# A change to a kernel

A Trainium2 kernel in raw Bass. Each change is traced through the code before it is run; then its result is given, and at the end why.

## The inputs

From the reference program:

~~~python
kernel_name = 'mk_macaron_d1_jaxref_r8_3f3598'
~~~

The reference program's inputs, by name, type and shape:

~~~text
L0_attn_x: float32 [2, 1024, 128]
L0_attn_q_w1: float32 [128, 128]
L0_attn_q_b1: float32 [128]
L0_attn_q_w2: float32 [128, 128]
L0_attn_q_b2: float32 [128]
L0_attn_k_w1: float32 [128, 128]
L0_attn_k_b1: float32 [128]
L0_attn_k_w2: float32 [128, 128]
L0_attn_k_b2: float32 [128]
L0_attn_v_w: float32 [128, 128]
L0_attn_v_b: float32 [128]
L0_attn_g_w: float32 [128, 128]
L0_attn_g_b: float32 [128]
L0_attn_p_w: float32 [128, 128]
L0_attn_p_b: float32 [128]
L0_ffn_cn_w1: float32 [128, 128]
L0_ffn_cn_b1: float32 [128]
L0_ffn_cn_w2: float32 [128, 64]
L0_ffn_cn_b2: float32 [64]
L0_ffn_cn_w3: float32 [64, 32]
L0_ffn_cn_b3: float32 [32]
L0_ffn_cn_w4: float32 [32, 1]
L0_ffn_cn_b4: float32 [1]
L0_ffn_gc_w1: float32 [128, 64]
L0_ffn_gc_b1: float32 [64]
L0_ffn_gc_w2: float32 [64, 32]
L0_ffn_gc_b2: float32 [32]
L0_ffn_gc_w3: float32 [32, 1]
L0_ffn_gc_b3: float32 [1]
L0_ffn_adaptive_range: float32 [1]
~~~

## The kernel

This version passes the check below.

~~~python
import concourse.bass as bass
import concourse.mybir as mybir
from concourse.alu_op_type import AluOpType as ALU
from contextlib import ExitStack
B, N, D, H = 2, 1024, 128, 16
HD = D // H
SLOTS = B * N // D
T = N // SLOTS
GROUPS, GS = 4, SLOTS // 4
GW = GS * D
CYCLES = 3
ITEMS = CYCLES * GROUPS
SCALE = HD ** -0.5
EPS = 1e-5
EXP_TOP = 2.0 ** 60
BASE_COUPLING = 0.1
EARLY = dict(ident=(0, 128), w1=(128, 256), w1t=(256, 384), vec=(384, 400), sel=(400, 402))
NET = dict(w2=(0, 64), w3=(64, 128), w4=(128, 132), gc1=(132, 196), gc2=(196, 228), gc3=(228, 229))
ATT = dict(q1=(0, 128), k1=(128, 256), v=(256, 384), g=(384, 512), q2=(512, 640), k2=(640, 768),
           p=(768, 896), mask=(896, 1024), ones=(1024, 1152))
C1, C2, PROD, SUM, AB2, TURN2, BASE, DIR, PART, AB3 = 0, 1, 2, 3, 4, 6, 8, 10, 12, 14
VEC = dict(b1=0, b2=1, b3=2, q1=3, k1=4, v=5, b4=6, gc1=7, gc2=8, gc3=9, range=10)
ROWS = dict(g=0, q2=1, k2=2, p=3)
def width(table):
    return max(end for _, end in table.values())
def build(nc, x, early, net, att, rows, out):
    f32, bf16 = mybir.dt.float32, mybir.dt.bfloat16
    ACT = mybir.ActivationFunctionType
    scratch = nc.dram_tensor("x_mid_scratch", (B * N, D), f32).ap()
    with ExitStack() as ctx:
        def sb(name, shape, dt=f32):
            return ctx.enter_context(nc.sbuf_tensor(name, shape, dt))
        def sem(name):
            return ctx.enter_context(nc.semaphore(name))
        early_sb = sb("early_sb", [128, width(EARLY)])
        net_sb = sb("net_sb", [128, width(NET)])
        att_sb = sb("att_sb", [128, width(ATT)])
        rows_sb = sb("rows_sb", [3, 4 * D])
        def E(name):
            return early_sb[:, EARLY[name][0]:EARLY[name][1]]
        def W(name, parts=128):
            return net_sb[0:parts, NET[name][0]:NET[name][1]]
        def A(name):
            return att_sb[:, ATT[name][0]:ATT[name][1]]
        def vec(name, parts=128):
            at = EARLY["vec"][0] + VEC[name]
            return early_sb[0:parts, at:at + 1]
        ident = E("ident")
        derived = sb("derived", [128, 4])
        half_b4, half_gb3, range_07, range_03 = (derived[:, i:i + 1] for i in range(4))
        minus_half = sb("minus_half", [128, GS])
        ones_bf = sb("ones_bf", [128, 128], bf16)
        row_rest = sb("row_rest", [3, 4 * D])
        row_hi = sb("row_hi", [3, 4 * D], bf16)
        row_mid = sb("row_mid", [3, 4 * D], bf16)
        row_lo = sb("row_lo", [3, 4 * D], bf16)
        row_pick = sb("row_pick", [3, 4 * D])
        row_part = sb("row_part", [3, 4 * D])
        bias_rows = sb("bias_rows", [128, 4 * D], bf16)
        x_in = sb("x_in", [128, SLOTS, D])
        x_mid = sb("x_mid", [128, SLOTS, D])
        x_att = sb("x_att", [128, SLOTS, D])
        x_out = sb("x_out", [128, SLOTS, D])
        ln = sb("ln", [128, SLOTS, D])
        tln = sb("tln", [128, SLOTS, D])
        lnT = sb("lnT", [128, SLOTS * D])
        pq = sb("pq", [128, SLOTS, 2, D])
        pre = sb("pre", [128, SLOTS, D])
        rot = sb("rot", [128, SLOTS, D])
        token_sum = sb("token_sum", [128, 2, GROUPS, B])
        stats = sb("stats", [128, 3 * GROUPS, GS, 6])
        moments = sb("moments", [128, 3 * GROUPS, GS, 2])
        small = sb("small", [128, 3 * GROUPS, 4, GS])
        h1 = sb("h1", [128, 2, GW])
        h2 = sb("h2", [128, 2, GW // 2])
        h3 = sb("h3", [128, 2, GW // 4])
        tf = sb("tf", [128, 2 * ITEMS, GS])
        coef = sb("coef", [128, 2, 16, GROUPS, GS])
        gf = sb("gf", [128, 2, 8])
        g2x = sb("g2x", [32, 2, 128])
        alpha = sb("alpha", [128, 2])
        h1q = sb("h1q", [128, B, SLOTS, T])
        h1k = sb("h1k", [128, B, SLOTS, T])
        vT = sb("vT", [128, B, SLOTS, T])
        gate = sb("gate", [128, SLOTS, D])
        qk = sb("qk", [128, 8, GS, D])
        am = sb("am", [128, B, D])
        ai = sb("ai", [128, B, D])
        zr = sb("zr", [128, B, D])
        zi = sb("zi", [128, B, D])
        mix = sb("mix", [128, B, D])
        og = sb("og", [128, H, SLOTS, HD])
        ogT = sb("ogT", [128, H, D])
        bank = [ctx.enter_context(nc.psum_tensor(f"bank{i}", [128, 512], f32)) for i in range(8)]
        trans_ps = bank[0:2]
        pq_ps = bank[2:4]
        l2_ps, l3_ps, l4_ps, gf_ps = bank[4:8]
        soft_ps = bank[2:6] + bank[0:2]
        x_loaded = [sem(f"x_loaded{g}") for g in range(GROUPS)]
        early_loaded, net_loaded, att_loaded, rows_loaded = (
            sem(n) for n in ("early_loaded", "net_loaded", "att_loaded", "rows_loaded"))
        x_mid_stored, x_att_loaded, out_stored = (sem(n) for n in ("x_mid_stored", "x_att_loaded", "out_stored"))
        ones_ready, consts_ready, signs_ready, bias_rows_ready, pool_step, dve_step = (
            sem(n) for n in ("ones_ready", "consts_ready", "signs_ready", "bias_rows_ready", "pool_step", "dve_step"))
        alpha_ready, terms_ready, straight_ready = (sem(n) for n in ("alpha_ready", "terms_ready", "straight_ready"))
        stats_ready, moments_ready, rstd_ready, ln_ready, tln_ready = (
            sem(n) for n in ("stats_ready", "moments_ready", "rstd_ready", "ln_ready", "tln_ready"))
        trans_done, trans_read, pq_done, pq_read = (
            sem(n) for n in ("trans_done", "trans_read", "pq_done", "pq_read"))
        coupling_ready, rot_ready, finish_coef_ready, twisted_ready = (
            sem(n) for n in ("coupling_ready", "rot_ready", "finish_coef_ready", "twisted_ready"))
        pre_ready, l2_done, gelu2_done, l3_done, gelu3_done, l4_done, tanh_done = (
            sem(n) for n in ("pre_ready", "l2_done", "gelu2_done", "l3_done", "gelu3_done", "l4_done", "tanh_done"))
        gf_pe, gf_act, x_mid_ready, x_out_ready = (sem(n) for n in ("gf_pe", "gf_act", "x_mid_ready", "x_out_ready"))
        proj1_done, proj1_read, qk_done, exp_done, clamp_done, log_done, soft_done = (
            sem(n) for n in ("proj1_done", "proj1_read", "qk_done", "exp_done", "clamp_done", "log_done",
                             "soft_done"))
        a_done, am_ready, zsum_done, mix_ready, mixed_done, og_ready, proj_done, x_att_ready = (
            sem(n) for n in ("a_done", "am_ready", "zsum_done", "mix_ready", "mixed_done", "og_ready",
                             "proj_done", "x_att_ready"))
        def use_ln(f, g):
            return 24 * f + (0, 1, 3, 5)[g]
        def use_pre(f, s):
            return 24 * f + ((2, 4, 6, 7)[s] if s < GROUPS else GROUPS + s)
        def use_ln_att(g):
            return 16 + g
        def use_og(hg):
            return 20 + hg
        LN_SRC = [x_in, x_mid, x_att]
        def group(t, g):
            return t[:, GS * g:GS * g + GS]
        block = ctx.enter_context(nc.Block())
        @block.sync
        def _(sp):
            x_v = x.rearrange("(p s) f -> p s f", p=128)
            for g in range(GROUPS):
                sp.dma_start(group(x_in, g), x_v[:, GS * g:GS * g + GS, :]).then_inc(x_loaded[g], 16)
            sp.dma_start(rows_sb[:, :], rows).then_inc(rows_loaded, 16)
            sp.dma_start(att_sb[:, :], att).then_inc(att_loaded, 16)
            s_v = scratch.rearrange("(p s) f -> p s f", p=128)
            for g in range(GROUPS):
                sp.wait_ge(x_mid_ready, g + 1)
                sp.dma_start(s_v[:, GS * g:GS * g + GS, :], group(x_mid, g)).then_inc(x_mid_stored, 16)
            sp.wait_ge(x_mid_stored, 16 * GROUPS)
            for b in range(B):
                sp.dma_start(x_att[T * b:T * b + T, :, :],
                             scratch[N * b:N * b + N, :].rearrange("(h t) f -> t h f", t=T)
                             ).then_inc(x_att_loaded, 16)
            for g in range(GROUPS):
                sp.wait_ge(x_out_ready, g + 1)
                for b in range(B):
                    dst = out[N * b + GS * T * g:N * b + GS * T * (g + 1), :].rearrange("(h t) f -> t h f", t=T)
                    sp.dma_start(dst, x_out[T * b:T * b + T, GS * g:GS * g + GS, :]).then_inc(out_stored, 16)
            sp.wait_ge(out_stored, 16 * GROUPS * B)
        @block.gpsimd
        def _(pool):
            steps = [0]
            def then(ins):
                steps[0] += 1
                ins.then_inc(pool_step, 1)
                pool.wait_ge(pool_step, steps[0])
            def rstd(n):
                mv, o = moments[:, n], small[:, n]
                pool.wait_ge(moments_ready, n + 1)
                nc.gpsimd.tensor_scalar(o[:, 0], mv[:, :, 0], -1.0, 0.0, ALU.mult, ALU.add)
                then(nc.gpsimd.tensor_scalar(o[:, 1], mv[:, :, 1], 1.0, EPS, ALU.mult, ALU.add))
                then(nc.gpsimd.tensor_tensor(o[:, 2], o[:, 1], minus_half[:, :], ALU.pow))
                nc.gpsimd.tensor_tensor(o[:, 3], o[:, 2], o[:, 0], ALU.mult).then_inc(rstd_ready, 1)
            def rotate(f, g):
                pool.wait_ge(coupling_ready, 2 * GROUPS * f + g + 1)
                for j in range(GS):
                    at = GS * g + j
                    last = nc.gpsimd.tensor_scalar(rot[:, at], pq[:, at, 0], coef[:, f, C1, g, j:j + 1],
                                                   -1.0, ALU.mult, ALU.mult)
                then(last)
                nc.gpsimd.tensor_tensor(group(rot, g), group(rot, g), group(pq, g)[:, :, 1],
                                        ALU.add).then_inc(rot_ready, 1)
            def finish_terms(f):
                def rows(first, count=1):
                    return coef[:, f, first:first + count].rearrange("p r g j -> p r (g j)")
                pool.wait_ge(coupling_ready, 2 * GROUPS * (f + 1))
                pool.wait_ge(alpha_ready, f + 1)
                nc.gpsimd.tensor_tensor(rows(PROD), rows(C1), rows(C2), ALU.mult)
                then(nc.gpsimd.tensor_tensor(rows(SUM), rows(C1), rows(C2), ALU.add))
                for row, src, by, plus in ((AB2, PROD, -0.5, 0.5), (AB2 + 1, SUM, 0.5, 0.0),
                                           (TURN2, SUM, -0.5, 0.0), (TURN2 + 1, PROD, -0.5, 0.5)):
                    last = nc.gpsimd.tensor_scalar(rows(row), rows(src), by, plus, ALU.mult, ALU.add)
                then(last)
                nc.gpsimd.tensor_scalar(rows(DIR, 2), rows(TURN2, 2), range_03, 0.0, ALU.mult, ALU.add)
                then(nc.gpsimd.tensor_scalar(rows(BASE, 2), rows(TURN2, 2), alpha[:, f:f + 1], 0.0,
                                             ALU.mult, ALU.add))
                nc.gpsimd.tensor_tensor(rows(BASE, 2), rows(BASE, 2), rows(AB2, 2),
                                        ALU.add).then_inc(terms_ready, 1)
            def scale_twisted(f, g):
                pool.wait_ge(tln_ready, GROUPS * f + g + 1)
                pool.wait_ge(finish_coef_ready, GROUPS * f + g + 1)
                for j in range(GS):
                    t = tln[:, GS * g + j]
                    last = nc.gpsimd.tensor_scalar(t, t, coef[:, f, AB3 + 1, g, j:j + 1], 0.0,
                                                   ALU.mult, ALU.add)
                last.then_inc(twisted_ready, 1)
            nc.gpsimd.memset(minus_half[:, :], -0.5)
            nc.gpsimd.memset(ones_bf[:, :], 1.0).then_inc(ones_ready, 1)
            then(nc.gpsimd.memset(bias_rows[:, :], 0.0))
            for g in range(GROUPS):
                rstd(g)
            pool.wait_ge(rows_loaded, 16)
            pool.wait_ge(early_loaded, 16)
            then(nc.gpsimd.tensor_copy(row_hi[:, :], rows_sb[:, :]))
            then(nc.gpsimd.tensor_tensor(row_rest[:, :], rows_sb[:, :], row_hi[:, :], ALU.subtract))
            then(nc.gpsimd.tensor_copy(row_mid[:, :], row_rest[:, :]))
            then(nc.gpsimd.tensor_tensor(row_rest[:, :], row_rest[:, :], row_mid[:, :], ALU.subtract))
            then(nc.gpsimd.tensor_scalar(row_pick[:, :], row_hi[:, :], ident[0:3, 0:1], 0.0, ALU.mult, ALU.add))
            then(nc.gpsimd.tensor_scalar(row_part[:, :], row_mid[:, :], ident[0:3, 1:2], 0.0, ALU.mult, ALU.add))
            then(nc.gpsimd.tensor_tensor(row_pick[:, :], row_pick[:, :], row_part[:, :], ALU.add))
            then(nc.gpsimd.tensor_scalar(row_part[:, :], row_rest[:, :], ident[0:3, 2:3], 0.0, ALU.mult, ALU.add))
            nc.gpsimd.tensor_tensor(bias_rows[0:3, :], row_pick[:, :], row_part[:, :],
                                    ALU.add).then_inc(bias_rows_ready, 1)
            pool.wait_ge(bias_rows_ready, 1)
            for g in range(GROUPS):
                rotate(0, g)
            finish_terms(0)
            scale_twisted(0, 0)
            for g in range(GROUPS):
                if g + 1 < GROUPS:
                    scale_twisted(0, g + 1)
                rstd(GROUPS + g)
            for g in range(GROUPS):
                rstd(2 * GROUPS + g)
            for g in range(GROUPS):
                rotate(1, g)
            finish_terms(1)
            for g in range(GROUPS):
                scale_twisted(1, g)
        @block.scalar
        def _(act):
            act.dma_start(early_sb[:, :], early).then_inc(early_loaded, 16)
            act.dma_start(net_sb[:, :], net).then_inc(net_loaded, 16)
            nc.scalar.preload_act_table_set("gelu_and_others")
            def take_transposed(use, dst, func=ACT.Identity, bias=0.0):
                act.wait_ge(trans_done, use + 1)
                nc.scalar.activation(dst, trans_ps[use % 2][:, :], func, bias=bias).then_inc(trans_read, 1)
            def gelu1(f, s):
                n = ITEMS * f + s
                if n >= 2:
                    act.wait_ge(l2_done, n - 1)
                take_transposed(use_pre(f, s), h1[:, n % 2], ACT.Gelu, vec("b1"))
            def gelu2(f, s):
                n = ITEMS * f + s
                act.wait_ge(l2_done, n + 1)
                if n >= 2:
                    act.wait_ge(l3_done, n - 1)
                nc.scalar.activation(h2[:, n % 2], l2_ps[:, 0:GW // 2], ACT.Gelu,
                                     bias=vec("b2")).then_inc(gelu2_done, 1)
            def gelu3(f, s):
                n = ITEMS * f + s
                act.wait_ge(l3_done, n + 1)
                if n >= 2:
                    act.wait_ge(l4_done, n - 1)
                nc.scalar.activation(h3[:, n % 2], l3_ps[:, 0:GW // 4], ACT.Gelu,
                                     bias=vec("b3")).then_inc(gelu3_done, 1)
            def tanh(f, s):
                n = ITEMS * f + s
                act.wait_ge(l4_done, n + 1)
                nc.scalar.activation(tf[:, n], l4_ps[:, 0:GS], ACT.Tanh, bias=half_b4, scale=0.5
                                     ).then_inc(tanh_done, 1)
            def take_ln(f, g):
                act.wait_ge(trans_done, use_ln(f, g) + 1)
                for b in range(B):
                    src = trans_ps[use_ln(f, g) % 2][:, :].rearrange("p (s b t) -> p b s t", s=GS, b=B)[:, b]
                    dst = lnT[:, GW * g:GW * g + GW].rearrange("p (s b t) -> p b s t", s=GS, b=B)[:, b]
                    last = nc.scalar.activation(dst, src, ACT.Identity, accum_out=token_sum[:, f, g, b:b + 1])
                last.then_inc(trans_read, 1)
            def normalise(n):
                act.wait_ge(rstd_ready, n + 1)
                layer, g = divmod(n, GROUPS)
                act.wait_ge((x_mid_ready, x_att_ready)[layer - 1], g + 1)
                for j in range(GS):
                    last = nc.scalar.activation(ln[:, GS * g + j], LN_SRC[layer][:, GS * g + j], ACT.Identity,
                                                scale=small[:, n, 2, j:j + 1], bias=small[:, n, 3, j:j + 1])
                last.then_inc(ln_ready, 1)
            def twist(f, g):
                src = group(ln, g).rearrange("p s (q e) -> p s q e", q=4)
                dst = group(tln, g).rearrange("p s (q e) -> p s q e", q=4)
                nc.scalar.activation(dst[:, :, 0:4:3], src[:, :, 2:0:-1], ACT.Identity)
                nc.scalar.activation(dst[:, :, 1:3], src[:, :, 3::-3], ACT.Identity,
                                     scale=-1.0).then_inc(tln_ready, 1)
            def context_step(f, k):
                act.wait_ge(gf_pe, 3 * f + k + 1)
                if k == 0:
                    ins = nc.scalar.activation(gf[0:64, f, 2:4], gf_ps[0:64, 8:10], ACT.Gelu, bias=vec("gc1", 64),
                                               scale=1.0 / N)
                elif k == 1:
                    wide = gf_ps[0:32, 16:18].unsqueeze(2).to_broadcast([32, B, T])
                    ins = nc.scalar.activation(g2x[:, f, :].rearrange("p (b t) -> p b t", b=B), wide, ACT.Gelu,
                                               bias=vec("gc2", 32))
                else:
                    ins = nc.scalar.activation(gf[:, f, 6:7], gf_ps[:, 24:25], ACT.Tanh, bias=half_gb3, scale=0.5)
                ins.then_inc(gf_act, 1)
            def ffn(f):
                for g in range(2):
                    if f:
                        normalise(2 * GROUPS + g)
                for g in range(2):
                    take_ln(f, g)
                gelu1(f, 0)
                for k in range(ITEMS + 2):
                    if k >= 2:
                        tanh(f, k - 2)
                    if 1 <= k < ITEMS + 1:
                        gelu2(f, k - 1)
                    if k + 1 < ITEMS and k >= GROUPS - 1:
                        gelu1(f, k + 1)
                    if 1 <= k < ITEMS + 1:
                        gelu3(f, k - 1)
                    if k + 2 < GROUPS:
                        if f:
                            normalise(2 * GROUPS + k + 2)
                        take_ln(f, k + 2)
                    if k + 1 < GROUPS:
                        gelu1(f, k + 1)
                    if k in (1, 2):
                        context_step(f, k - 1)
                    if k == 2:
                        context_step(f, 2)
                    if GROUPS <= k < 2 * GROUPS:
                        twist(f, k - GROUPS)
            act.wait_ge(early_loaded, 16)
            for dst, src, by in ((half_b4, "b4", 0.5), (half_gb3, "gc3", 0.5), (range_07, "range", 0.7),
                                 (range_03, "range", 0.3)):
                ins = nc.scalar.activation(dst, vec(src), ACT.Identity, scale=by)
            ins.then_inc(consts_ready, 1)
            for p in (0, 96):
                m = early_sb[p:p + 32, EARLY["w1t"][0]:EARLY["w1t"][1]]
                ins = nc.scalar.activation(m, m, ACT.Identity, scale=-1.0)
            ins.then_inc(signs_ready, 1)
            act.wait_ge(consts_ready, 1)
            ffn(0)
            def take_proj1(g, i):
                dst, bias = ((h1q, vec("q1")), (h1k, vec("k1")), (vT, vec("v")), (gate, 0.0))[i]
                act.wait_ge(proj1_done, 4 * g + i + 1)
                if i == 3:
                    d, src = group(dst, g).rearrange("p s e -> p (s e)"), bank[2 + i][:, :]
                else:
                    d = dst[:, :, GS * g:GS * g + GS, :].rearrange("p b s t -> p s b t")
                    src = bank[2 + i][:, :].rearrange("p (s b t) -> p s b t", s=GS, b=B)
                nc.scalar.activation(d, src, ACT.Gelu, bias=bias).then_inc(proj1_read, 1)
            normalise(GROUPS)
            take_transposed(use_ln_att(0), lnT[:, 0:GW])
            for g in range(GROUPS):
                take_proj1(g, 0)
                if g + 1 < GROUPS:
                    normalise(GROUPS + g + 1)
                take_proj1(g, 1)
                take_proj1(g, 2)
                if g + 1 < GROUPS:
                    take_transposed(use_ln_att(g + 1), lnT[:, GW * (g + 1):GW * (g + 2)])
                take_proj1(g, 3)
            nc.scalar.preload_act_table_set("natural_log_exp_and_others")
            for n in range(8 + 2):
                if n < 8:
                    act.wait_ge(qk_done, n + 1)
                    e = qk[:, n].rearrange("p s e -> p (s e)")
                    nc.scalar.activation(e, soft_ps[n % 6][:, :], ACT.Exp).then_inc(exp_done, 1)
                if n >= 2:
                    act.wait_ge(clamp_done, n - 1)
                    e = qk[:, n - 2].rearrange("p s e -> p (s e)")
                    nc.scalar.activation(e, e, ACT.Ln, bias=1.0).then_inc(log_done, 1)
            nc.scalar.preload_act_table_set("gelu_and_others")
            for hg in range(GROUPS):
                take_transposed(use_og(hg), group(ogT, hg).rearrange("p h e -> p (h e)"))
            ffn(1)
        @block.vector
        def _(dve):
            steps = [0]
            def then(ins):
                steps[0] += 1
                ins.then_inc(dve_step, 1)
                dve.wait_ge(dve_step, steps[0])
            def bn_stats(n):
                layer, g = divmod(n, GROUPS)
                if layer == 0:
                    dve.wait_ge(x_loaded[g], 16)
                else:
                    dve.wait_ge((x_mid_ready, x_att_ready)[layer - 1], g + 1)
                for j in range(GS):
                    last = nc.vector.bn_stats(stats[:, n, j], LN_SRC[layer][:, GS * g + j])
                last.then_inc(stats_ready, 1)
                dve.wait_ge(stats_ready, n + 1)
                for j in range(GS):
                    last = nc.vector.bn_aggr(moments[:, n, j], stats[:, n, j])
                last.then_inc(moments_ready, 1)
            def normalise(g):
                dve.wait_ge(rstd_ready, g + 1)
                for j in range(GS):
                    last = nc.vector.tensor_scalar(ln[:, GS * g + j], x_in[:, GS * g + j],
                                                   small[:, g, 2, j:j + 1], small[:, g, 3, j:j + 1],
                                                   ALU.mult, ALU.add)
                last.then_inc(ln_ready, 1)
            def take_pq(f, g):
                for half in range(2):
                    dve.wait_ge(pq_done, 2 * (GROUPS * f + g) + half + 1)
                    at = GS * g + 2 * half
                    nc.vector.tensor_copy(pq[:, at:at + 2].rearrange("p s k e -> p (s k e)"),
                                          pq_ps[half][:, :]).then_inc(pq_read, 1)
            def update(f, s):
                cycle, g = divmod(s, GROUPS)
                dve.wait_ge(tanh_done, ITEMS * f + s - GROUPS + 1)
                nc.vector.tensor_scalar(coef[:, f, C1 + cycle - 1, g], tf[:, ITEMS * f + s - GROUPS], range_03,
                                        alpha[:, f:f + 1], ALU.mult, ALU.add).then_inc(coupling_ready, 1)
                dve.wait_ge(coupling_ready, 2 * GROUPS * f + s - GROUPS + 1)
                if cycle == 2:
                    dve.wait_ge(rot_ready, GROUPS * f + g + 1)
                for j in range(GS):
                    at = GS * g + j
                    if cycle == 1:
                        turn, base = pq[:, at, 1], pq[:, at, 0]
                    else:
                        turn, base = rot[:, at], pre[:, at]
                    nc.vector.scalar_tensor_tensor(
                        pre[:, at], turn, coef[:, f, C1 + cycle - 1, g, j:j + 1], base,
                        ALU.mult, ALU.add).then_inc(pre_ready, 1)
            def finish_coef(f, g):
                dve.wait_ge(tanh_done, ITEMS * f + 2 * GROUPS + g + 1)
                dve.wait_ge(terms_ready, f + 1)
                t = tf[:, ITEMS * f + 2 * GROUPS + g].unsqueeze(1).to_broadcast([128, 2, GS])
                then(nc.vector.tensor_tensor(coef[:, f, PART:PART + 2, g], coef[:, f, DIR:DIR + 2, g], t,
                                             ALU.mult))
                nc.vector.tensor_tensor(coef[:, f, AB3:AB3 + 2, g], coef[:, f, PART:PART + 2, g],
                                        coef[:, f, BASE:BASE + 2, g], ALU.add).then_inc(finish_coef_ready, 1)
            def finish_straight(f, g):
                src, dst = ((x_in, x_mid), (x_att, x_out))[f]
                dve.wait_ge(finish_coef_ready, GROUPS * f + g + 1)
                for j in range(GS):
                    at = GS * g + j
                    last = nc.vector.scalar_tensor_tensor(
                        dst[:, at], ln[:, at], coef[:, f, AB3, g, j:j + 1], src[:, at], ALU.mult, ALU.add)
                last.then_inc(straight_ready, 1)
            def finish_twisted(f, g):
                dst = (x_mid, x_out)[f]
                dve.wait_ge(straight_ready, GROUPS * f + g + 1)
                dve.wait_ge(twisted_ready, GROUPS * f + g + 1)
                nc.vector.tensor_tensor(group(dst, g), group(dst, g), group(tln, g),
                                        ALU.add).then_inc((x_mid_ready, x_out_ready)[f], 1)
            def ffn_cycles(f):
                dve.wait_ge(consts_ready, 1)
                dve.wait_ge(gf_act, 3 * f + 3)
                nc.vector.tensor_scalar(alpha[:, f:f + 1], gf[:, f, 6:7], range_07, BASE_COUPLING,
                                        ALU.mult, ALU.add).then_inc(alpha_ready, 1)
                dve.wait_ge(alpha_ready, f + 1)
                for s in range(GROUPS, ITEMS):
                    update(f, s)
                finish_coef(f, 0)
                finish_straight(f, 0)
                for g in range(GROUPS):
                    if g + 1 < GROUPS:
                        finish_coef(f, g + 1)
                        finish_straight(f, g + 1)
                    finish_twisted(f, g)
                    if f == 0:
                        bn_stats(GROUPS + g)
            bn_stats(0)
            bn_stats(1)
            for g in range(GROUPS):
                normalise(g)
                if g + 2 < GROUPS:
                    bn_stats(g + 2)
                if g == 2:
                    take_pq(0, 0)
            for g in range(1, GROUPS):
                take_pq(0, g)
            ffn_cycles(0)
            def mix_first(b):
                dve.wait_ge(a_done, b + 1)
                nc.vector.tensor_tensor(am[:, b], bank[6 + b][:, 0:D], A("mask"), ALU.mult).then_inc(am_ready, 1)
            def mix_second(b):
                dve.wait_ge(zsum_done, b + 1)
                nc.vector.tensor_scalar(zr[:, b], bank[6 + b][:, D:2 * D], float(D), None, ALU.add)
                dve.wait_ge(am_ready, b + 1)
                then(nc.vector.tensor_tensor(ai[:, b], am[:, b], ident, ALU.add))
                then(nc.vector.reciprocal(zi[:, b], zr[:, b]))
                nc.vector.tensor_tensor(mix[:, b], ai[:, b], zi[:, b], ALU.mult).then_inc(mix_ready, 1)
            dve.wait_ge(att_loaded, 16)
            for n in range(8 + 3):
                if n >= 3:
                    dve.wait_ge(log_done, n - 2)
                    e = qk[:, n - 3].rearrange("p s e -> p (s e)")
                    nc.vector.tensor_tensor(e, e, soft_ps[(n - 3) % 6][:, :], ALU.max).then_inc(soft_done, 1)
                if n < 8:
                    dve.wait_ge(exp_done, n + 1)
                    e = qk[:, n].rearrange("p s e -> p (s e)")
                    nc.vector.tensor_scalar(e, e, EXP_TOP, None, ALU.min).then_inc(clamp_done, 1)
                if n == 8:
                    mix_first(0)
                if n == 9:
                    mix_second(0)
            mix_first(1)
            mix_second(1)
            for g in range(GROUPS):
                dve.wait_ge(mixed_done, g + 1)
                nc.vector.tensor_tensor(og[:, :, GS * g:GS * g + GS, :].rearrange("p h j n -> p j h n"),
                                        bank[2 + g][:, :].rearrange("p (j h n) -> p j h n", j=GS, h=H),
                                        group(gate, g).rearrange("p j (h n) -> p j h n", h=H),
                                        ALU.mult).then_inc(og_ready, 1)
            dve.wait_ge(x_att_loaded, 16 * B)
            for hg in range(GROUPS):
                dve.wait_ge(proj_done, hg + 1)
                r = group(x_att, hg).rearrange("p h e -> p (h e)")
                nc.vector.tensor_tensor(r, bank[2 + hg][:, :], r, ALU.add).then_inc(x_att_ready, 1)
                bn_stats(2 * GROUPS + hg)
            for g in range(GROUPS):
                take_pq(1, g)
            ffn_cycles(1)
        @block.tensor
        def _(pe):
            def keep_warm(free_bank, times):
                for _ in range(times):
                    nc.tensor.matmul(free_bank[:, 0:128], ones_bf[:, :], ones_bf[:, :], start=True, stop=True)
            def transpose_group(use, tiles, first_ready=None):
                if use >= 2:
                    pe.wait_ge(trans_read, use - 1)
                for j, tile in enumerate(tiles):
                    if first_ready is not None:
                        pe.wait_ge(pre_ready, first_ready + j)
                    last = nc.tensor.transpose(trans_ps[use % 2][:, D * j:D * j + D], tile, ident)
                last.then_inc(trans_done, 1)
            def transpose_ln(layer, g, use):
                pe.wait_ge(ln_ready, GROUPS * layer + g + 1)
                transpose_group(use, [ln[:, GS * g + j] for j in range(GS)])
            def products_pq(f, g):
                pe.wait_ge(trans_read, use_ln(f, g) + 1)
                for half in range(2):
                    if f or g:
                        pe.wait_ge(pq_read, 2 * (GROUPS * f + g) + half - 1)
                    for j in range(2):
                        at = D * (GS * g + 2 * half + j)
                        last = nc.tensor.matmul(pq_ps[half][:, 2 * D * j:2 * D * (j + 1)], lnT[:, at:at + D],
                                                early_sb[:, EARLY["w1"][0]:EARLY["w1t"][1]],
                                                start=True, stop=True)
                    last.then_inc(pq_done, 1)
            def transpose_pre(f, s):
                cycle, g = divmod(s, GROUPS)
                if cycle == 0:
                    pe.wait_ge(pq_read, 2 * (GROUPS * f + g) + 2)
                    tiles = [pq[:, GS * g + j, 0] for j in range(GS)]
                    transpose_group(use_pre(f, s), tiles)
                else:
                    tiles = [pre[:, GS * g + j] for j in range(GS)]
                    transpose_group(use_pre(f, s), tiles, first_ready=GS * (2 * GROUPS * f + s - GROUPS) + 1)
            def layer2(f, s):
                n = ITEMS * f + s
                pe.wait_ge(trans_read, use_pre(f, s) + 1)
                if n:
                    pe.wait_ge(gelu2_done, n)
                if n == ITEMS:
                    pe.wait_ge(x_att_ready, 3)
                for half in range(2):
                    last = nc.tensor.matmul(l2_ps[64 * half:64 * half + 64, 0:GW // 2], W("w2"),
                                            h1[:, n % 2, GW // 2 * half:GW // 2 * (half + 1)],
                                            start=True, stop=True)
                last.then_inc(l2_done, 1)
            def layer3(f, s):
                n = ITEMS * f + s
                pe.wait_ge(gelu2_done, n + 1)
                if n:
                    pe.wait_ge(gelu3_done, n)
                if n == ITEMS:
                    pe.wait_ge(x_att_ready, 4)
                for half in range(2):
                    last = nc.tensor.matmul(l3_ps[64 * half:64 * half + 64, 0:D], W("w3"),
                                            h2[:, n % 2, D * half:D * half + D], start=True, stop=True)
                last.then_inc(l3_done, 1)
            def layer4(f, s):
                n = ITEMS * f + s
                pe.wait_ge(gelu3_done, n + 1)
                if n:
                    pe.wait_ge(tanh_done, n)
                nc.tensor.matmul(l4_ps[:, 0:GS], h3[:, n % 2], W("w4"), start=True, stop=True).then_inc(l4_done, 1)
            def context_step(f, k):
                if k == 0:
                    pe.wait_ge(trans_read, use_ln(f, GROUPS - 1) + 1)
                    for g in range(GROUPS):
                        ins = nc.tensor.matmul(gf_ps[0:64, 8:10], W("gc1"), token_sum[:, f, g],
                                               start=(g == 0), stop=(g == GROUPS - 1))
                else:
                    pe.wait_ge(gf_act, 3 * f + k)
                    if k == 1:
                        ins = nc.tensor.matmul(gf_ps[0:32, 16:18], W("gc2", 64), gf[0:64, f, 2:4],
                                               start=True, stop=True)
                    else:
                        ins = nc.tensor.matmul(gf_ps[:, 24:25], g2x[:, f], W("gc3", 32), start=True, stop=True)
                ins.then_inc(gf_pe, 1)
            def ffn(f):
                transpose_ln(2 * f, 0, use_ln(f, 0))
                transpose_ln(2 * f, 1, use_ln(f, 1))
                products_pq(f, 0)
                transpose_pre(f, 0)
                for k in range(ITEMS + 2):
                    if k >= 2:
                        layer4(f, k - 2)
                    if k + 1 < ITEMS and k >= GROUPS - 1:
                        transpose_pre(f, k + 1)
                    if 1 <= k < ITEMS + 1:
                        layer3(f, k - 1)
                    if k + 2 < GROUPS:
                        transpose_ln(2 * f, k + 2, use_ln(f, k + 2))
                    if k < GROUPS:
                        layer2(f, k)
                    if k == 2:
                        context_step(f, 1)
                    if k + 1 < GROUPS:
                        products_pq(f, k + 1)
                        transpose_pre(f, k + 1)
                    if k == 1:
                        context_step(f, 0)
                    if k == 2:
                        context_step(f, 2)
                    if GROUPS <= k < ITEMS:
                        layer2(f, k)
            def biased(dst, row, tiles, weights):
                bias = bias_rows[:, D * ROWS[row]:D * ROWS[row] + D].unsqueeze(1).to_broadcast([128, GS, D])
                nc.tensor.matmul(dst[:, :].rearrange("p (j e) -> p j e", j=GS), ones_bf[:, :], bias,
                                 start=True, stop=False, skip_group_check=True)
                for j, tile in enumerate(tiles):
                    last = nc.tensor.matmul(dst[:, D * j:D * j + D], tile, weights, start=False,
                                            stop=(j == GS - 1), skip_group_check=True)
                return last
            pe.wait_ge(ones_ready, 1)
            keep_warm(gf_ps, 50)
            pe.wait_ge(early_loaded, 16)
            pe.wait_ge(net_loaded, 16)
            pe.wait_ge(signs_ready, 1)
            ffn(0)
            pe.wait_ge(gelu2_done, ITEMS)
            pe.wait_ge(gelu3_done, ITEMS)
            pe.wait_ge(att_loaded, 16)
            pe.wait_ge(bias_rows_ready, 1)
            transpose_ln(1, 0, use_ln_att(0))
            for g in range(GROUPS):
                pe.wait_ge(trans_read, use_ln_att(g) + 1)
                for i, name in enumerate(("q1", "k1", "v")):
                    if g:
                        pe.wait_ge(proj1_read, 4 * (g - 1) + i + 1)
                    nc.tensor.matmul(bank[2 + i][:, :], A(name), lnT[:, GW * g:GW * g + GW],
                                     start=True, stop=True).then_inc(proj1_done, 1)
                if g + 1 < GROUPS:
                    transpose_ln(1, g + 1, use_ln_att(g + 1))
                if g:
                    pe.wait_ge(proj1_read, 4 * g)
                biased(bank[5], "g", [lnT[:, D * (GS * g + j):D * (GS * g + j + 1)] for j in range(GS)],
                       A("g")).then_inc(proj1_done, 1)
            def softplus_inputs(i):
                b, u = divmod(i, 2)
                for x_, (h, row) in enumerate(((h1q, "q2"), (h1k, "k2"))):
                    n = 2 * i + x_
                    if i == 2:
                        pe.wait_ge(trans_read, use_ln_att(GROUPS - 1) + 1)
                    elif i < 2:
                        pe.wait_ge(proj1_read, 4 * (GROUPS - 1) + n + 1)
                    else:
                        pe.wait_ge(soft_done, n - 5)
                    tiles = [h[:, b, 8 * u + 2 * j:8 * u + 2 * j + 2, :].rearrange("p s t -> p (s t)")
                             for j in range(GS)]
                    biased(soft_ps[n % 6], row, tiles, A(row)).then_inc(qk_done, 1)
            def product_qk(i):
                b, u = divmod(i, 2)
                pe.wait_ge(soft_done, 2 * i + 2)
                if i == 0:
                    pe.wait_ge(tanh_done, ITEMS)
                for j in range(GS):
                    last = nc.tensor.matmul(bank[6 + b][:, 0:D], qk[:, 2 * i + 1, j], qk[:, 2 * i, j],
                                            start=(u == 0 and j == 0), stop=(u == 1 and j == GS - 1))
                if u == 1:
                    last.then_inc(a_done, 1)
            def z_sum(b):
                pe.wait_ge(am_ready, b + 1)
                nc.tensor.matmul(bank[6 + b][:, D:2 * D], A("ones"), am[:, b], start=True,
                                 stop=True).then_inc(zsum_done, 1)
            softplus_inputs(0)
            softplus_inputs(1)
            softplus_inputs(2)
            product_qk(0)
            softplus_inputs(3)
            product_qk(1)
            z_sum(0)
            product_qk(2)
            product_qk(3)
            z_sum(1)
            for g in range(GROUPS):
                pe.wait_ge(soft_done, 8)
                pe.wait_ge(mix_ready, B)
                for j in range(GS):
                    for b in range(B):
                        last = nc.tensor.matmul(bank[2 + g][T * b:T * b + T, D * j:D * j + D],
                                                vT[:, b, GS * g + j, :], mix[:, b], start=True, stop=True)
                last.then_inc(mixed_done, 1)
            pe.wait_ge(og_ready, GROUPS)
            def transpose_og(hg):
                transpose_group(use_og(hg), [og[:, GS * hg + j].rearrange("p j n -> p (j n)") for j in range(GS)])
            transpose_og(0)
            for hg in range(GROUPS):
                if hg + 1 < GROUPS:
                    transpose_og(hg + 1)
                pe.wait_ge(trans_read, use_og(hg) + 1)
                biased(bank[2 + hg], "p", [ogT[:, GS * hg + j] for j in range(GS)], A("p")).then_inc(proj_done, 1)
            pe.wait_ge(x_att_ready, 2)
            ffn(1)
def kernel(**inputs):
    import numpy as np
    import concourse.bacc as bacc
    from concourse import mybir as mb
    from concourse.bass_utils import run_bass_kernel_spmd
    a = {k.replace("L0_", "", 1): np.asarray(v) for k, v in inputs.items()}
    early = np.zeros((128, width(EARLY)), np.float32)
    net = np.zeros((128, width(NET)), np.float32)
    att = np.zeros((128, width(ATT)), np.float32)
    def put(dst, table, name, value, row=0, col=0):
        c = table[name][0] + col
        dst[row:row + value.shape[0], c:c + value.shape[1]] = value
    put(early, EARLY, "ident", np.eye(128, dtype=np.float32))
    w1 = a["ffn_cn_w1"]
    put(early, EARLY, "w1", w1)
    put(early, EARLY, "w1t", np.concatenate([w1[64:96], w1[96:128], w1[0:32], w1[32:64]]))
    for b in range(B):
        early[T * b:T * b + T, EARLY["sel"][0] + b] = 1.0 / N
    columns = dict(b1=(a["ffn_cn_b1"], 1), b2=(a["ffn_cn_b2"], 2), b3=(a["ffn_cn_b3"], 4),
                   q1=(a["attn_q_b1"], 1), k1=(a["attn_k_b1"], 1), v=(a["attn_v_b"], 1), b4=(a["ffn_cn_b4"], 128),
                   gc1=(a["ffn_gc_b1"], 1), gc2=(a["ffn_gc_b2"], 1), gc3=(a["ffn_gc_b3"], 128),
                   range=(a["ffn_adaptive_range"], 128))
    for name, (value, times) in columns.items():
        v = np.tile(value, times)
        early[0:v.shape[0], EARLY["vec"][0] + VEC[name]] = v
    put(net, NET, "w2", a["ffn_cn_w2"])
    for i in range(2):
        put(net, NET, "w3", a["ffn_cn_w3"], 64 * i, 32 * i)
    for i, slot in enumerate((0, 2, 1, 3)):
        put(net, NET, "w4", a["ffn_cn_w4"], 32 * i, slot)
    for i in (1, 2, 3):
        put(net, NET, f"gc{i}", a[f"ffn_gc_w{i}"])
    for name, key in dict(q1="q_w1", k1="k_w1", v="v_w", g="g_w", q2="q_w2", k2="k_w2", p="p_w").items():
        put(att, ATT, name, a["attn_" + key].T)
    put(att, ATT, "mask", np.kron(np.eye(H), np.full((HD, HD), SCALE)).astype(np.float32))
    put(att, ATT, "ones", np.ones((128, 128), np.float32))
    rows = np.tile(np.concatenate([a["attn_g_b"], a["attn_q_b2"], a["attn_k_b2"], a["attn_p_b"]])[None], (3, 1))
    arrays = dict(x=np.ascontiguousarray(a["attn_x"].reshape(B * N, D)), early=early, net=net, att=att,
                  rows=np.ascontiguousarray(rows))
    nc = bacc.Bacc("TRN2", target_bir_lowering=False, num_devices=1)
    args = [nc.dram_tensor(f"in_{k}", v.shape, mb.dt.from_np(v.dtype), kind="ExternalInput").ap()
            for k, v in arrays.items()]
    out = nc.dram_tensor("out_x", (B * N, D), mb.dt.float32, kind="ExternalOutput").ap()
    build(nc, *args, out)
    r = run_bass_kernel_spmd(nc, [{f"in_{k}": v for k, v in arrays.items()}], core_ids=[0])
    return r.results[0]["out_x"].reshape(B, N, D)
~~~

## The check

Each version is built for the chip and then run in the instruction-level simulator with its race detector on. The run must end, and the outputs must be finite and agree with the reference within bounds. A version can fail by a data race, a semaphore race, a deadlock, NaN or inf, wrong values, a read of memory that it has not written, or a refusal by the build. The simulator fills memory that was never written with NaN and refuses most reads of bytes that still belong to an earlier tile. The race detector takes semaphore waits and drains, with what follows from them, as order. Queue order serves between TensorE's matmuls and transposes, except in the row-tile case below; on another engine it does not order a compute instruction's write after an earlier compute instruction's read, whatever the distance. It also counts as data races, when nothing orders them, two engines on one PSUM bank and 32-partition quadrant, reads included; two matmuls from different row tiles of one tiling mode into one bank and quadrant; and two Pool instructions in which different Q7 cores both read or both write the same 16 partitions, the cores being counted from each operand's start partition. A wait on an engine's compute instruction covers its earlier compute instructions. Most reads of SBUF or PSUM bytes last written under another tensor's name are refused, padding included.

## Change 1, to the kernel above

~~~diff
--- before.py
+++ after.py
@@ -303,26 +303,31 @@
                         normalise(2 * GROUPS + g)
                 for g in range(2):
                     take_ln(f, g)
-                gelu1(f, 0)
-                for k in range(ITEMS + 2):
+                for k in range(GROUPS):
+                    if k >= 1:
+                        gelu2(f, k - 1)
+                    gelu1(f, k)
                     if k >= 2:
                         tanh(f, k - 2)
-                    if 1 <= k < ITEMS + 1:
-                        gelu2(f, k - 1)
-                    if k + 1 < ITEMS and k >= GROUPS - 1:
-                        gelu1(f, k + 1)
-                    if 1 <= k < ITEMS + 1:
+                    if k >= 1:
                         gelu3(f, k - 1)
+                    if k == 2:
+                        context_step(f, 1)
                     if k + 2 < GROUPS:
                         if f:
                             normalise(2 * GROUPS + k + 2)
                         take_ln(f, k + 2)
-                    if k + 1 < GROUPS:
+                    if k in (1, 2):
+                        context_step(f, 2 * k - 2)
+                gelu1(f, GROUPS)
+                for k in range(GROUPS, ITEMS + 2):
+                    if k + 1 < ITEMS:
                         gelu1(f, k + 1)
-                    if k in (1, 2):
-                        context_step(f, k - 1)
-                    if k == 2:
-                        context_step(f, 2)
+                    if k < ITEMS + 1:
+                        gelu2(f, k - 1)
+                    if k < ITEMS + 1:
+                        gelu3(f, k - 1)
+                    tanh(f, k - 2)
                     if GROUPS <= k < 2 * GROUPS:
                         twist(f, k - GROUPS)
             act.wait_ge(early_loaded, 16)
@@ -594,29 +599,30 @@
                 transpose_ln(2 * f, 0, use_ln(f, 0))
                 transpose_ln(2 * f, 1, use_ln(f, 1))
                 products_pq(f, 0)
-                transpose_pre(f, 0)
-                for k in range(ITEMS + 2):
+                for k in range(GROUPS):
+                    transpose_pre(f, k)
                     if k >= 2:
                         layer4(f, k - 2)
-                    if k + 1 < ITEMS and k >= GROUPS - 1:
-                        transpose_pre(f, k + 1)
-                    if 1 <= k < ITEMS + 1:
+                    if k >= 1:
                         layer3(f, k - 1)
+                    if k == 2:
+                        context_step(f, 1)
                     if k + 2 < GROUPS:
                         transpose_ln(2 * f, k + 2, use_ln(f, k + 2))
-                    if k < GROUPS:
-                        layer2(f, k)
-                    if k == 2:
-                        context_step(f, 1)
                     if k + 1 < GROUPS:
                         products_pq(f, k + 1)
+                    if k in (1, 2):
+                        context_step(f, 2 * k - 2)
+                    layer2(f, k)
+                transpose_pre(f, GROUPS)
+                for k in range(GROUPS, ITEMS + 2):
+                    layer4(f, k - 2)
+                    if k < ITEMS:
+                        layer2(f, k)
+                    if k < ITEMS + 1:
+                        layer3(f, k - 1)
+                    if k + 1 < ITEMS:
                         transpose_pre(f, k + 1)
-                    if k == 1:
-                        context_step(f, 0)
-                    if k == 2:
-                        context_step(f, 2)
-                    if GROUPS <= k < ITEMS:
-                        layer2(f, k)
             def biased(dst, row, tiles, weights):
                 bias = bias_rows[:, D * ROWS[row]:D * ROWS[row] + D].unsqueeze(1).to_broadcast([128, GS, D])
                 nc.tensor.matmul(dst[:, :].rearrange("p (j e) -> p j e", j=GS), ones_bf[:, :], bias,
~~~

### Trace

1. Hunks in order.
 - ACT `ffn`: one loop over k becomes two. The first covers k=0..3 with order gelu2(k-1), gelu1(k), tanh(k-2), gelu3(k-1), context_step(1) at k=2, take_ln(k+2), context_step(2k-2) at k=1,2. Then comes a lone `gelu1(f, GROUPS)`. The second covers k=4..13 with order gelu1(k+1), gelu2(k-1), gelu3(k-1), tanh(k-2), twist. It touches trans_ps, l2/l3/l4/gf_ps, h1, h2, h3, tf and semaphores trans_done, trans_read, l2_done, gelu2_done, l3_done, gelu3_done, l4_done, tanh_done, gf_pe, gf_act.
 - PE `ffn`: the same split. First loop: transpose_pre(k), layer4(k-2), layer3(k-1), context_step(1) at k=2, transpose_ln(k+2), products_pq(k+1), context_step(2k-2), layer2(k). Then `transpose_pre(f, GROUPS)`. Second loop: layer4(k-2), layer2(k), layer3(k-1), transpose_pre(k+1). Same banks and semaphores as before the change.
 No buffer, shape or operand is new.

2. Use numbers for f=0. use_ln gives 0, 1, 3, 5; use_pre gives 2, 4, 6, 7 for s=0..3 and s+4 for s>=4. The PE issues uses 0, 1, then k=0: 2, 3; k=1: 4, 5; k=2: 6; k=3: 7; then 8. ACT takes 0, 1, then 2, 3, 4, 5, 6, 7, 8. Both are in sequence, so the counts on trans_done and trans_read still name the right use.

3. First trip, k=0. PE: transpose_pre(0) waits pq_read>=2 and trans_read>=1. transpose_ln(2), use 3, waits trans_read>=2. products_pq(1) waits trans_read>=2, and pq_read>=1 then >=2. layer2(0) waits trans_read>=3. ACT: gelu1(0) waits trans_done>=3 and take_ln(2) waits trans_done>=4. DVE supplies pq_read by take_pq(0,0) after normalise(2), which needs only rstd. All are met.

4. k=1. Could `context_step(f, 0)` on the PE now stall, since it waits trans_read>=6? ACT order is gelu2(0) (l2_done>=1, from layer2(0)), gelu1(1) (trans_done>=5), gelu3(0) (l3_done>=1), take_ln(3) (trans_done>=6). The PE gives transpose_pre(1), layer3(0) after gelu2_done>=1, then transpose_ln(3) after trans_read>=4, all ahead of context_step(0). take_ln(3) then raises trans_read to 6, so it does not stall. ACT context_step(0) gets gf_pe=1. layer2(1) waits trans_read>=5 and gelu2_done>=1, both met.

5. k=2. PE: transpose_pre(2) (pq_read>=6, trans_read>=5), layer4(0) (gelu3_done>=1), layer3(1) (gelu2_done>=2, and ACT gelu2(1) has l2_done=2). context_step(1) needs gf_act>=1. products_pq(3) needs trans_read>=6. context_step(2) needs gf_act>=2. layer2(2) needs trans_read>=7 and gelu2_done>=2. ACT: gelu2(1), gelu1(2), tanh(0) on l4_done>=1, gelu3(1), context_step(1), context_step(2). The index `2 * k - 2` gives 0 and 2, so steps 0, 1, 2 each run once in order on both engines. All are met.

6. k=3. PE: transpose_pre(3) (pq_read>=8, trans_read>=6), layer4(1) (gelu3_done>=2, tanh_done>=1), layer3(2) (gelu2_done>=3), layer2(3) (trans_read>=8, gelu2_done>=3). ACT: gelu2(2) (l2_done>=3), gelu1(3) (trans_done>=8, l2_done>=2), tanh(1) (l4_done>=2), gelu3(2) (l3_done>=3). All are met. At the end gelu2_done=3, because only gelu2(0), gelu2(1), gelu2(2) have been issued. l2_done reaches 4.

7. Between the loops. PE transpose_pre(4), use 8, waits trans_read>=7 and pre_ready>=1..4. DVE update(0,4) waits tanh_done>=1 and, through alpha, gf_act>=3; both hold from steps 5 and 6. So trans_done becomes 9 and ACT gelu1(4) (l2_done>=3, trans_done>=9) runs, giving trans_read=9.

8. Second loop, k=4, PE side. Order: `layer4(f, k - 2)` is layer4(2), needing gelu3_done>=3 and tanh_done>=2, which hold. Next is `layer2(f, k)`, layer2(4), with n=4: `pe.wait_ge(trans_read, use_pre(f, s) + 1)` is 9, met; `pe.wait_ge(gelu2_done, n)` is 4, while the count stands at 3. The fourth increment comes from gelu2(3). layer3(3) and transpose_pre(5) stand behind this wait in PE program order.

9. Second loop, k=4, ACT side. The first call is `gelu1(f, k + 1)`, gelu1(5). n=5 waits l2_done>=4, met by layer2(3). Then `act.wait_ge(trans_done, use + 1)` with use_pre(0,5)=9 asks for trans_done>=10. The count is 9, and the tenth is transpose_pre(5). gelu2(3) stands behind this wait in ACT program order.

10. Do these close a cycle? The PE is held at layer2(4) until gelu2(3). ACT is held at gelu1(5) until transpose_pre(5). transpose_pre(5) follows layer2(4) on the PE, and gelu2(3) follows gelu1(5) on ACT. Could another instruction supply either count? gelu2_done is incremented only in `gelu2`, and trans_done only in `transpose_group`, which only the PE calls. Could the TensorE queue reorder around the wait? The Trainium skill's TensorE page limits reordering to weight loads pulled ahead; matmuls stay in program order, and a transpose is a matmul. So the cycle is real on every schedule.

11. Comparison with the old order at k=4: PE ran transpose_pre(5) before layer2(4), and ACT ran gelu2(3) before gelu1(5). Either one alone breaks the loop; the change removed both.

12. Remaining places, before the stop. l2_ps overwrite is still guarded by gelu2_done, h1 by l2_done, h2 by l3_done, h3 by l4_done, and trans_ps by trans_read use-1. gf_ps columns are written only after gf_act has covered the earlier read. The moved calls carry their waits inside the helpers, so no access lost an ordering and no read precedes its write up to k=4. Later trips, and f=1, are never reached.

13. Weighing. The only fault found is the PE/ACT wait cycle at the first trip of the second loop: layer2(4) on gelu2_done>=4 against gelu1(5) on trans_done>=10. It does not depend on timing, and the earlier trips show nothing that would be reported ahead of it. The forecast is a deadlock in the first FFN.

Verdict before the run: it deadlocks (chance of passing: 2 in 100).

### Result

The version deadlocked.

~~~text
DeadlockException: Deadlock detected!
simulate(): machine quiescent with 35 timeline(s) still parked — deadlock:
  core 0 I-1435: parked on SemWait { wait: SyncWait { sync_type: semaphore, id: 135, ant_name: Some("gelu2_done"), wait_mode: sem_ge_imm, wait_value: Some(4), wait_reg: None }, receive_overhead_ns: 29 }
  core 0 I-151: parked on SemWait { wait: SyncWait { sync_type: semaphore, id: 129, ant_name: Some("coupling_ready"), wait_mode: sem_ge_imm, wait_value: Some(3), wait_reg: None }, receive_overhead_ns: 35 }
[cut]
~~~

## Trying a fix

Steps 8 to 10 found this fault: the message's `gelu2_done` >= 4 is `layer2(4)`'s wait. The parked `coupling_ready` >= 3 fits Pool's `rotate(0, 2)`, downstream of it; the rest is cut. Putting `gelu2(k - 1)` ahead of `gelu1(k + 1)` breaks the cycle and keeps the new PE order.

~~~diff
--- before.py
+++ after.py
@@ -322,8 +322,8 @@
                 gelu1(f, GROUPS)
                 for k in range(GROUPS, ITEMS + 2):
+                    if k < ITEMS + 1:
+                        gelu2(f, k - 1)
                     if k + 1 < ITEMS:
                         gelu1(f, k + 1)
-                    if k < ITEMS + 1:
-                        gelu2(f, k - 1)
                     if k < ITEMS + 1:
                         gelu3(f, k - 1)
~~~

With l2_done at 4 and l3_done at 3, `gelu2(3)` releases `layer2(4)`, then `layer3(3)` and `transpose_pre(5)`, which feeds `gelu1(5)`. Later trips repeat this: `transpose_pre(k + 1)` needs `tanh(k - 3)`, issued one trip earlier. Buffer guards travel inside the helpers, and use order stays equal on both engines. The remaining risk is the second FFN, whose moved calls the failed run never reached; its counts also close, so a pass is likely. Chance of passing: 93 in 100.

The patched version passed the check.

The pass confirms that swapping the two ACT calls ends the deadlock, and that the second FFN, which the failing run never reached, also runs through; the patched version was not run on a chip. It is a cure that adds no wait. It gives up issuing `gelu1(f, k + 1)` before `gelu2(f, k - 1)`. Moving `transpose_pre(f, k + 1)` before `layer2(f, k)` on the PE is the other place.

## Why change 1 failed

The rule comes from the code: each engine's program meets its waits in order, so no increment may stand behind a wait that another engine can release only after receiving it. Before the change both engines issued the needed producer first, which step 11 sets out. The Trainium skill's TensorE page lets only weight loads move ahead, so a chip would hang too; not run.

The trace in hindsight. Steps 8 to 10 decided it, and they hold. The message shows the PE half of the cycle; the ACT half is not in the printed lines and rests on the count. The result settles what step 13 weighed, whether anything is reported before the cycle: nothing was. Of step 11's claim that either old order alone breaks the loop, the patched version bears out the ACT half, since it leaves the new PE order in place; the PE half was not run alone. Step 12 stopped before the later trips and f=1; the patched version ran through both and nothing was reported there.

To carry over. When the loop of one engine or of both over shared pipelined stages is reordered, compare what each engine waits for with what stands behind the other engine's current wait, using semaphore counts. Start at the first trip of each new loop, and then check the steady trips and the last ones.
